# A change to a kernel

A Trainium2 kernel in raw Bass. Each change is traced through the code before it is run; then its result is given, and at the end why.

## The inputs

From the reference program:

~~~python
kernel_name = 'mk_gps_d2_gnn_r8_9f1b54'
~~~

The reference program's inputs, by name, type and shape:

~~~text
x: float32 [6250, 256]
src: int32 [206250]
dst: int32 [206250]
edge_type_16: int32 [206250]
L0_gnn_W: float32 [256, 256]
L0_gnn_attn_l: float32 [1, 8, 32]
L0_gnn_attn_r: float32 [1, 8, 32]
L0_gnn_bias: float32 [256]
L0_mix_Wqkv: float32 [256, 768]
L0_mix_Wproj: float32 [256, 256]
L0_mix_bproj: float32 [256]
L0_mix_ln_g: float32 [256]
L0_mix_ln_b: float32 [256]
L0_mix_Wg1: float32 [256, 64]
L0_mix_bg1: float32 [64]
L0_mix_Wg2: float32 [64, 256]
L0_mix_bg2: float32 [256]
L0_ffn_gamma: float32 [256]
L0_ffn_beta: float32 [256]
L0_ffn_Wr: float32 [256, 8]
L0_ffn_br: float32 [8]
L0_ffn_W1: float32 [8, 256, 512]
L0_ffn_b1: float32 [8, 512]
L0_ffn_W2: float32 [8, 512, 256]
L0_ffn_b2: float32 [8, 256]
L1_gnn_basis: float32 [8, 256, 256]
L1_gnn_comp: float32 [16, 8]
L1_gnn_root: float32 [256, 256]
L1_gnn_bias: float32 [256]
L1_mix_Wq: float32 [256, 256]
L1_mix_Wkv: float32 [512, 256]
L1_mix_Wproj: float32 [256, 256]
L1_mix_bproj: float32 [256]
L1_ffn_router_w: float32 [8, 256]
L1_ffn_w1: float32 [8, 256, 256]
L1_ffn_b1: float32 [8, 256]
L1_ffn_w2: float32 [8, 256, 256]
L1_ffn_b2: float32 [8, 256]
~~~

## The kernel

This version passes the check below. Parts that the changes do not touch are left out, as marked.

~~~python
from contextlib import ExitStack, contextmanager
import concourse.bass as bass
from concourse import mybir
P = 128
G = 8
R = 7
LAG = 4
GE = G * P
C = 256
KC = C // P
HEADS = 8
D = C // HEADS
REL = 16
NE = 8
U = 4
AHEAD = 3
BASE = 6
HW = D + 1
HC1 = HEADS * HW
HROW = HC1 + HEADS
MROW = HC1 + REL
# ... lines 22 to 32 left out
ds = bass.ds
# ... lines 34 to 74 left out
def normalise_stats(nc, name, src, mean, rstd, eps, NB, twice=False, width=C, rstd_twice=None, six=None):
# ... lines 76 to 79 left out
    with ExitStack() as c:
# ... lines 81 to 84 left out
        spread = c.enter_context(nc.sbuf_tensor(name + "_spread", [P, n, NB], F32))
        root = c.enter_context(nc.sbuf_tensor(name + "_root", [P, n, NB], F32))
        var_ready = c.enter_context(nc.semaphore(name + "_var_ready"))
        root_ready = c.enter_context(nc.semaphore(name + "_root_ready"))
        flat = six[:].rearrange("p b s -> p (b s)")
        with nc.Block() as block:
            @block.vector
            def _(v):
# ... lines 93 to 101 left out
                for q, (_, more, least) in enumerate(scales):
                    v.tensor_scalar(spread[:, q, :], tmp[:, 2, :], more / C, least, ALU.mult, ALU.add)
                v.drain()
                for q, (_, more, least) in enumerate(scales):
# ... lines 106 to 117 left out
def opening(nc, z, S, k, mean, rstd, rstd2, ratio, wqc):
# ... lines 119 to 125 left out
    with ExitStack() as c:
        sem = c.enter_context(semaphores(nc, "op_"))
        sb = lambda n, s, d=F32: c.enter_context(nc.sbuf_tensor("op_" + n, s, d))
# ... lines 129 to 163 left out
        row = sb("row", [P, 2, HROW])
# ... lines 165 to 168 left out
        of_bounds, of_weights, of_late, made, cvt, tab, tab2, tab3, ended = (sem(x) for x in (
            "of_bounds", "of_weights", "of_late", "made", "cvt", "tab", "tab2", "tab3", "ended"))
        held, used, begun = (sem(x) for x in ("held", "used", "begun"))
        x_in = [sem(f"x_in{q}") for q in range(len(spans))]
        ready, folding, folded, var_ready, root_ready, scaled = (sem(x) for x in (
            "ready", "folding", "folded", "var_ready", "root_ready", "scaled"))
        staged, turned, back, both, kept, rowed = (sem(x) for x in (
            "staged", "turned", "back", "both", "kept", "rowed"))
        stored = [sem("stored0"), sem("stored1")]
        turns_out = [sem(f"turns_out{u}") for u in range(4)]
        ints, others = hold[:, 0:z.COLS], hold[:, z.COLS:2 * z.COLS]
        turns = hold[:, 0:2 * z.ROWS * GE].rearrange("p (q n) -> p q n", q=2)
        with nc.Block() as block:
# ... lines 182 to 233 left out
            def _(p):
# ... lines 235 to 238 left out
                p.memset(k.ones[:], 1.0)
                p.iota(limit[:], [[0, 1]], base=0, channel_multiplier=P,
# ... lines 241 to 245 left out
                p.iota(iotas[:], [[1, P]], base=0, channel_multiplier=0)
                p.iota(k.pair_group[:], [[1, nch * P]], base=0, channel_multiplier=0)
                p.iota(gid[:], [[P, nch]], base=0, channel_multiplier=1,
                       allow_small_or_imprecise_dtypes=True)
                p.iota(blockno[:], [[1, NB - 1]], base=1, channel_multiplier=0,
                       allow_small_or_imprecise_dtypes=True)
                p.iota(place_i[:], [[0, 1]], base=0, channel_multiplier=1)
                p.iota(k.place[:], [[0, 1]], base=0, channel_multiplier=1,
                       allow_small_or_imprecise_dtypes=True).then_inc(made, 1)
                p.wait_ge(ready, 1)
# ... lines 256 to 263 left out
            def _(act):
# ... lines 265 to 276 left out
                for b in range(NB):
# ... lines 278 to 280 left out
                    act.activation(kn[:, b * C:(b + 1) * C], psK[:, b % 2, 0:C], ACT.Identity, scale=ratio[:, b:b + 1]
# ... lines 282 to 319 left out
            def _(v):
                v.memset(st[:], 1.0).then_inc(ready, 1)
# ... lines 322 to 332 left out
                def stats(q):
# ... lines 334 to 345 left out
                    for n, (more, least) in enumerate(scales):
                        v.tensor_scalar(spread[:, n, lo:hi], tmp[:, 2, lo:hi], more / C, least, ALU.mult, ALU.add)
                    v.drain()
                    for n, (more, least) in enumerate(scales):
# ... lines 350 to 369 left out
                v.tensor_copy(k.iota[:], iotas[:])
# ... lines 371 to 377 left out
                for b in range(NB):
# ... lines 379 to 384 left out
                    v.tensor_scalar(row[:, u, HC1:HROW], psH[:, u, C:C + HEADS], share, None, ALU.mult)
                    v.tensor_scalar(row[:, u, 0:HC1].rearrange("p (h w) -> p h w", w=HW)[:, :, 0:D],
# ... lines 387 to 412 left out
                    if b == rows_at:
                        v.wait_ge(held, 16)
                        v.tensor_tensor(hold[:], hold[:], parts[:].to_broadcast([P, z.CHUNKS * GE]), ALU.bitwise_and)
# ... lines 416 to 418 left out
                        v.tensor_scalar(k.pair_node[:], blocks[:], float(P), None, ALU.mult)
                        v.tensor_tensor(k.pair_group[:], k.pair_group[:], k.pair_block[:], ALU.subtract)
                        v.drain()
                        v.tensor_scalar(k.pair_group[:], k.pair_group[:], z.NGT - 1, None, ALU.min)
# ... lines 423 to 435 left out
        lowed, low_turned, low_known, low_spread, topped, top_turned, known, normed, normed_too, less, powered, summed = (
            sem(x) for x in ("lowed", "low_turned", "low_known", "low_spread", "topped", "top_turned", "known",
                             "normed", "normed_too", "less", "powered", "summed"))
        psC = psH
        types = hold[:, 0:z.COLS]
        with nc.Block() as block:
            @block.gpsimd
            def _(p):
                for b in range(NB):
                    if b % 3 == 2:
                        continue
                    if b >= 4:
                        p.wait_ge(summed, b - 3)
# ... lines 449 to 473 left out
            def _(pe):
# ... lines 475 to 484 left out
                pe.matmul(psT[:, 0, 0:2], k.ones[0:1, :], lowest[:], start=True, stop=True).then_inc(low_spread, 1)
                for b in range(NB):
# ... lines 487 to 495 left out
                    t.then_inc(summed, 1)
            @block.vector
            def _(v):
# ... lines 499 to 502 left out
                for kc in range(KC):
                    o = v.tensor_scalar(kcol[:, kc, :], k.ones[:], top[:, kc:kc + 1], None, ALU.mult)
# ... lines 505 to 513 left out
                for b in range(NB):
                    if b >= 4:
                        v.wait_ge(summed, b - 3)
# ... lines 517 to 521 left out
                    if b == 1:
                        v.wait_ge(low_spread, 1)
                        v.tensor_copy(k.least[:, 0:1], psT[:, 0, 0:1])
                        v.tensor_scalar(k.least[:, 1:2], psT[:, 0, 1:2], -1.0, None, ALU.mult)
                    if b == 4:
                        v.tensor_scalar(starts[:], starts[:], -BIG, None, ALU.mult).then_inc(begun, 1)
                    if b == 8:
                        v.wait_ge(held, 80)
                        v.tensor_copy(k.dstf[:], ints)
# ... lines 531 to 535 left out
        step, worked = sem("step"), sem("worked")
# ... lines 537 to 576 left out
def mix_out(nc, z, k, S, wqc, ratio):
# ... lines 578 to 581 left out
    with ExitStack() as c:
        sem = c.enter_context(semaphores(nc, "mo_"))
        sb = lambda n, s, d=F32: c.enter_context(nc.sbuf_tensor("mo_" + n, s, d))
# ... lines 585 to 593 left out
        bias = sb("bias", [P, 2, C])
# ... lines 595 to 602 left out
        of_first, of_weights, prepared, halved, joined, turned_bias, curve_ready, hidden, gelu, gated, sig, timed, projected, added, biased = (
            sem(x) for x in ("of_first", "of_weights", "prepared", "halved", "joined", "turned_bias", "curve_ready", "hidden", "gelu", "gated", "sig",
                             "timed", "projected", "added", "biased"))
        x_in = [sem(f"x_in{i}") for i in range(NQ)]
        saved = [sem(f"saved{u}") for u in range(4)]
# ... lines 608 to 610 left out
        loads = [(g2[:], S["L0_mix_Wg2"]),
                 (wp[:], rows_of(S["L0_mix_Wproj"])), (bias[:, 0, :], S["L0_mix_bproj"].partition_broadcast(P)),
                 (bias[:, 1, :], S["L0_gnn_bias"].partition_broadcast(P))]
# ... lines 614 to 619 left out
        with nc.Block() as block:
# ... lines 621 to 642 left out
            def _(p):
                p.wait_ge(joined, 1)
                for b in range(NB + 8):
                    if b % 8 == 2 and b // 8 < R:
                        fetch(p, k, k.h_dram, k.src_at, k.ring, k.gathered, b // 8)
                    if b < NB:
                        p.tensor_tensor(rows(b), rows(b), bias[:, 0, :], ALU.add).then_inc(biased, 1)
# ... lines 650 to 653 left out
            def _(act):
                def curve(i):
                    act.wait_ge(hidden, i + 1)
                    act.activation(hid[:, i % 2, 0:size(i)], psG[:, i % 2, 0:size(i)], ACT.Gelu, bias=bg[:, 0:1]
# ... lines 658 to 660 left out
                for i in range(NQ):
                    if i + 1 < NQ:
                        curve(i + 1)
                    for m in range(KC):
# ... lines 665 to 667 left out
                        act.activation(gate[:, m, 0:size(i)], psV[:, m, 0:size(i)], ACT.Tanh, bias=half[:, m:m + 1],
                                       scale=0.5).then_inc(sig, 1)
# ... lines 670 to 723 left out
            def _(v):
# ... lines 725 to 740 left out
                v.tensor_tensor(bias[:, 0, :], bias[:, 0, :], bias[:, 1, :], ALU.add).then_inc(joined, 1)
# ... lines 742 to 753 left out
def report_groups(nc, z, block, k, gathered, ready, room, freed, start, flags=None, flagged=None):
    @block.sync
    def _(sp):
# ... lines 757 to 766 left out
        for g in range(z.NGT):
# ... lines 768 to 771 left out
            sp.sem_inc(ready, 1)
            past = g - LAG
            if past >= 0:
                pair = sp.value_load(k.last_pair[0:1, past:past + 1], min_val=1, max_val=z.T)
                sp.wait_ge(freed, pair + start)
                sp.sem_inc(room, 1)
                if flags is not None and past % G == G - 1 and past // G + 2 < batches:
                    flags_of(past // G + 2)
def fetch(p, k, table, rows, ring, gathered, g):
    for j in range(G):
        p.indirect_dma_start(ring[:, (g % R) * G + j, :], None, table,
                             bass.IndirectOffsetOnAxis(ap=rows[:, g * G + j:g * G + j + 1], axis=0)
                             ).then_inc(gathered[g % R], 16)
def gather_groups(nc, z, block, k, table, rows, ring, gathered, room, go, begun=0):
    @block.gpsimd
    def _(p):
        for g in range(begun, z.NG):
            if g >= R:
                p.wait_ge(room, g - R + 1)
            p.sem_inc(go, 1)
            fetch(p, k, table, rows, ring, gathered, g)
class Ahead:
    def __init__(self, eng, c, name, table, lo, n, most):
        self.eng, self.table, self.lo, self.n, self.most = eng, table, lo, n, most
        self.regs = [c.enter_context(eng.register(f"{name}{q}")) for q in range(n)]
    def load(self, t):
        self.eng.load(self.regs, self.table[0:1, ds(t + self.lo, self.n)])
        self.values = [self.eng.snap(r, min_val=0, max_val=self.most) for r in self.regs]
    def at(self, d):
        return self.values[d - self.lo]
def one_of(eng, table, t, most):
    return eng.value_load(table[0:1, ds(t, 1)], min_val=0, max_val=most)
def done(t):
    return t + BASE + 1
def start_at(eng, value, *sems):
    for s in sems:
        eng.sem_inc(s, value)
def attention(nc, z, k, S, early):
    NB = z.NB
    with ExitStack() as c:
        sem = c.enter_context(semaphores(nc, "ga_"))
        sb = lambda n, s, d=F32: c.enter_context(nc.sbuf_tensor("ga_" + n, s, d))
        attend(nc, z, k, S)
        early.close()
        rows = k.xb[:].rearrange("p (b f) -> p b f", f=XW)
        heads = rows[:, :, 0:HC1].rearrange("p b (h w) -> p b h w", w=HW)
# ... lines 818 to 822 left out
        with nc.Block() as block:
            restored = [sem(f"restored{q}") for q in range(len(parts))]
# ... lines 825 to 830 left out
            def _(v):
# ... lines 832 to 834 left out
                for q, (lo, hi) in enumerate(parts):
                    n = hi - lo
                    v.drain()
                    v.tensor_tensor(mean[:, 0:n, :].rearrange("p b (h d) -> p b h d", d=D), heads[:, lo:hi, :, 0:D],
                                    rden[:, lo:hi, :].unsqueeze(3).to_broadcast([P, n, HEADS, D]), ALU.mult)
                    v.drain()
                    v.wait_ge(restored[q], 16)
                    v.tensor_tensor(rows[:, lo:hi, 0:C], mean[:, 0:n, :], xs[:, lo:hi, :], ALU.add)
def numbers(nc, k, sem, psN):
    with nc.Block() as block:
        @block.tensor
        def _(pe):
            pe.matmul(psN[:, 0:P], k.ones[0:1, :], k.iota[0:1, :], start=True, stop=True)
def spread_nodes(pe, k, psB, g, half):
    return pe.matmul(psB[:, half * 512:(half + 1) * 512], k.pick[:, ds(g % 64, 1)].to_broadcast([P, P]),
                     k.node_rows[:, ds(g // 64 * GE + half * 512, 512)], start=True, stop=True)
def attend(nc, z, k, S):
    A2 = 2 * HEADS
# ... lines 853 to 858 stand in the diff
        ring = k.ring
        flags = sb("flags", [GH, 2 * G * P], BF16)
        hot = sb("hot", [P, U, G, P])
        hot_t = sb("hot_t", [P, 2, GE], BF16)
        sta = sb("sta", [P, G, HEADS])
        scan = sb("scan", [GH, P])
        apart = sb("apart", [P, GE], BF16)
        here = sb("here", [P, z.NCH * P])
        ends = sb("ends", [P, G, HEADS])
        peaks = sb("peaks", [P, 2, G, HEADS], BF16)
        red = sb("red", [P, HEADS])
        both = sb("both", [P, 2, 2, G + 1, HEADS])
        own = sb("own", [P, HEADS])
        theirs = sb("theirs", [P, G, HEADS])
        split = sb("split", [P, z.NB * HEADS * PARTS], BF16)
        bent = sb("bent", [P, 2, G + 1, HEADS])
        arg = sb("arg", [P, 2, G + 1, HEADS])
        msg = sb("msg", [P, 2, G, MROW])
        psN = c.enter_context(nc.psum_tensor("ga_psN", [P, 512], F32))
        psW = c.enter_context(nc.psum_tensor("ga_psW", [P, 512], F32))
        psB = c.enter_context(nc.psum_tensor("ga_psB", [P, GE], F32))
# ... lines 880 to 885 stand in the diff
            "ready", "room", "go", "pe_go", "staged", "turned", "scanned", "spread", "spent", "marked"))
        shifts, args, weights, messages, summed = (
            sem(x) for x in ("shifts", "args", "weights", "messages", "summed"))
        psQ_v = psI[:, 2 * P:2 * P + GH].rearrange("p (j h) -> p j h", j=G)
# ... lines 890 to 896 stand in the diff
                rows = k.a12[:].rearrange("p (b a) -> p b a", a=A2)
                left = msg[:].rearrange("p u j f -> p (u j f)")[:, 0:z.NB * HEADS].rearrange("p (b h) -> p b h", h=HEADS)
                parts = split[:].rearrange("p (b h a) -> p b h a", h=HEADS, a=PARTS)
                v.tensor_scalar(rows[:, :, 0:HEADS], rows[:, :, HEADS:], 0.0, k.least[:, 0:1], ALU.mult, ALU.add)
                v.tensor_copy(parts[:, :, :, 2], rows[:, :, HEADS:])
                v.drain()
                v.tensor_copy(parts[:, :, :, 0], rows[:, :, 0:HEADS])
                v.tensor_tensor(left, rows[:, :, HEADS:], parts[:, :, :, 2], ALU.subtract)
                v.drain()
                v.tensor_tensor(parts[:, :, :, 1], rows[:, :, 0:HEADS], parts[:, :, :, 0], ALU.subtract)
                v.tensor_copy(parts[:, :, :, 3], left)
                v.drain()
                v.tensor_tensor(parts[:, :, :, 4], left, parts[:, :, :, 3], ALU.subtract)
                v.tensor_scalar(here[:], k.pair_node[:], k.place[:, 0:1], -1.0, ALU.add, ALU.mult)
        numbers(nc, k, sem, psN)
        with nc.Block() as block:
            report_groups(nc, z, block, k, gathered, ready, room, messages, BASE - 1, flags, flagged)
            gather_groups(nc, z, block, k, k.h_dram, k.src_at, ring, gathered, room, go, R)
            def slot(g):
                return (g % R) * G
            @block.scalar
# ... lines 918 to 923 stand in the diff
                    if not early or t + 1 >= 0:
# ... lines 925 to 937 stand in the diff
                        act.drain()
                        act.activation(hot_t[:, (u + 3) % 2, :], apart[:], ACT.Relu, bias=k.ones[:, 0:1], scale=-1.0
# ... lines 940 to 949 stand in the diff
                pe.sem_inc(summed, BASE)
                pe.sem_inc(spread, BASE - 4)
                def sum_up(t, u, part):
                    for j in part:
                        o = pe.matmul(psS[:, u % 2, 0:MROW], hot[:, u, j, :], msg[:, u % 2, j, :],
                                      start=j == 0, stop=j == G - 1)
                    return o
                def step(t, u, group, block_no):
                    early = isinstance(t, int)
                    now = t + BASE if early else pe.snap(t + BASE)
                    n0, n2, n3, n4 = (not early or t + q >= 0 for q in (0, 2, 3, 4))
                    if n0:
                        pe.wait_ge(messages, now)
                        sum_up(t, u, range(0, G // 2))
                    if n3:
                        pe.wait_ge(spent, now)
                        spread_nodes(pe, k, psB, group(3), 0)
                        spread_nodes(pe, k, psB, group(3), 1).then_inc(spread, 1)
                    if n2:
                        pe.wait_ge(shifts, now)
                        for j in range(G):
                            pe.matmul(psL_v[:, j, :, :], hot_t[:, u % 2, j * P:(j + 1) * P],
# ... lines 972 to 977 stand in the diff
                                pe.matmul(psX_v[:, j, :], ones, peaks[:, q, j, :], start=q == 0, stop=q == 1)
                    if n4:
                        pe.wait_ge(scanned, now)
                        pe.sem_inc(pe_go, 1)
                        pe.transpose(psI[:, 2 * P:2 * P + GH], scan[:], k.ident[0:GH, 0:GH])
                    pe.wait_ge(staged, now)
                    pe.sem_inc(pe_go, 1)
                    pe.transpose(psI[0:GH, 0:P], sta[:].rearrange("p j h -> p (j h)"), k.ident[:]).then_inc(turned, 1)
                    if n0:
                        sum_up(t, u, range(G // 2, G)).then_inc(summed, 1)
                for t in range(-5, U):
                    step(t, t % U, lambda d: one_of(pe, k.pair_group, max(t + d, 0), z.NGT - 1),
                         lambda d: one_of(pe, k.pair_block, max(t + d, 0), z.NB - 1))
                with pe.Fori(1, z.T // U) as i, ExitStack() as held:
                    groups = Ahead(pe, held, "pe_g", k.pair_group, 3, U, z.NGT - 1)
                    blocks = Ahead(pe, held, "pe_b", k.pair_block, 2, U, z.NB - 1)
# ... lines 994 to 998 left out
            def _(v):
                v.sem_inc(shifts, BASE - 3)
                v.sem_inc(marked, BASE - 4)
                v.sem_inc(scanned, BASE - 5)
                v.sem_inc(args, BASE - 2)
                v.sem_inc(messages, BASE - 1)
                def fade(t, u, b):
                    heads = k.xb[:, ds(b * XW, HC1)].rearrange("p (h w) -> p h w", w=HW)
                    v.tensor_tensor(heads, heads, w[:, u % 2, G, :].unsqueeze(2).to_broadcast([P, HEADS, HW]),
# ... lines 1008 to 1011 left out
                def step(t, u, group, block_no):
                    early = isinstance(t, int)
                    now = t + BASE if early else v.snap(t + BASE)
                    n0, n1, n2, n3 = (not early or t + q >= 0 for q in (0, 1, 2, 3))
                    before = not early or t >= 1
# ... lines 1017 to 1023 left out
                    v.wait_ge(turned, now)
                    if n3:
                        lasts = k.last[:, ds(group(3) * G, G)].unsqueeze(2).to_broadcast([P, G, HEADS])
# ... lines 1027 to 1035 left out
                    if n1:
                        v.tensor_tensor(both[:, s1, 0, 0:G, :], ring[:, ds(slot(group(1)), G), HC1:HROW], theirs[:],
# ... lines 1038 to 1041 left out
                    if n2:
                        v.scalar_tensor_tensor(own[:], red[:], k.least[:, 0:1], tops[:, 0:HEADS], ALU.add, ALU.max)
                        v.tensor_tensor(both[:, s2, 0, G, :], tops[:, 0:HEADS], tops[:, HEADS:], ALU.add)
                    if before:
                        fade(t - 1, u + 1, block_no(-1))
                    v.drain()
                    if n1:
                        v.scalar_tensor_tensor(bent[:], both[:, s1, :, :, :], SLOPE, both[:, s1, :, :, :], ALU.mult,
                                               ALU.max)
                    if n2:
                        v.tensor_copy(pieces[:, :, 0], own[:])
                    v.drain()
                    if n2:
                        v.tensor_tensor(pieces[:, :, 1], own[:], pieces[:, :, 0], ALU.subtract).then_inc(shifts, 1)
                    if n1:
                        v.tensor_tensor(arg[:, s1, :, :], bent[:, 0, :, :], bent[:, 1, :, :], ALU.subtract).then_inc(args, 1)
                    if n0:
# ... lines 1059 to 1066 stand in the diff
                    if before:
                        add_up(t - 1, u + 1, block_no(-1))
                    if n1:
                        g = group(1)
                        v.tensor_tensor(msg[:, s1, :, HC1:], psN[:, 0:REL].unsqueeze(1).to_broadcast([P, G, REL]),
                                        k.etf[:, ds(g * G, G)].unsqueeze(2).to_broadcast([P, G, REL]), ALU.is_equal)
                        v.wait_ge(weights, now)
                        v.scalar_tensor_tensor(
                            msg[:, s1, :, 0:HC1].rearrange("p j (h w) -> p j h w", w=HW),
                            w[:, s1, 0:G, :].unsqueeze(3).to_broadcast([P, G, HEADS, HW]), MOST,
                            ring[:, ds(slot(g), G), 0:HC1].rearrange("p j (h w) -> p j h w", w=HW),
                            ALU.min, ALU.mult).then_inc(messages, 1)
                for t in range(-4, U):
                    step(t, t % U, lambda d: one_of(v, k.pair_group, max(t + d, 0), z.NGT - 1),
                         lambda d: one_of(v, k.pair_block, max(t + d, 0), z.NB - 1))
                with v.Fori(1, z.T // U) as i, ExitStack() as held:
                    groups = Ahead(v, held, "dve_g", k.pair_group, 1, U + 3, z.NGT - 1)
# ... lines 1084 to 1090 left out
                fade(t, t, one_of(v, k.pair_block, t, z.NB - 1))
                v.drain()
                v.wait_ge(summed, t + 1 + BASE)
                add_up(t, t, one_of(v, k.pair_block, t, z.NB - 1))
class Later:
    pass
def relation_rows(nc, z, k, S, late):
# ... lines 1098 to 1100 left out
    with ExitStack() as c:
        sem = c.enter_context(semaphores(nc, "rr_"))
        sb = lambda n, s, d=F32: c.enter_context(nc.sbuf_tensor("rr_" + n, s, d))
# ... lines 1104 to 1109 left out
        bias = sb("bias", [P, 2, C])
# ... lines 1111 to 1126 left out
        of_keys, of_basis, of_late, ready, staged, turned, back, keyed, floored, powered, kept_keys, summed = (
            sem(x) for x in ("of_keys", "of_basis", "of_late", "ready", "staged", "turned", "back", "keyed",
                             "floored", "powered", "kept_keys", "summed"))
        saved = [sem("saved0"), sem("saved1")]
        late_loads = [
            (wv[:], rows_of(S["L1_mix_Wv_t"])), (wp[:], rows_of(S["L1_mix_Wproj_t"])),
            (late.wq[:], rows_of(S["L1_mix_Wq_t"])), (late.root[:], rows_of(S["L1_gnn_root"])),
            (bias[:, 0, :], S["L1_gnn_bias"].partition_broadcast(P)),
            (bias[:, 1, :], S["L1_mix_bproj"].partition_broadcast(P))]
        with nc.Block() as block:
# ... lines 1137 to 1153 left out
            def _(p):
                start_at(p, BASE, staged)
                p.wait_ge(ready, 1)
                for b in range(NB):
                    p.wait_ge(summed, done(b - 4))
# ... lines 1159 to 1161 left out
            def _(act):
                start_at(act, BASE, back, powered)
                def turn(b, u):
# ... lines 1165 to 1168 left out
                    act.nop()
                    act.copy(xt[:, u % 2, :], psT[:, u % 2, 0:C]).then_inc(back, 1)
                def raise_up(b, u):
                    act.wait_ge(floored, done(b))
                    act.nop()
                    act.activation(low[:, u % 2, :], low[:, u % 2, :], ACT.Exp).then_inc(powered, 1)
                def step(b, u):
                    turn(b + 2, u + 2)
                    raise_up(b + 1, u + 1)
# ... lines 1178 to 1183 left out
            def _(pe):
                start_at(pe, BASE, turned, keyed, summed)
                pe.wait_ge(ready, 1)
# ... lines 1187 to 1202 left out
                def context(b, u, last=False):
# ... lines 1204 to 1207 left out
                    t.then_inc(summed, 1)
                def step(b, u):
                    turn(b + 2, u + 2)
                    key(b + 1, u + 1)
                    context(b, u)
# ... lines 1213 to 1221 left out
            def _(v):
                start_at(v, BASE, floored, kept_keys)
                v.memset(zero[:], 0.0)
                v.memset(st[:], 1.0).then_inc(ready, 2)
# ... lines 1226 to 1240 left out
                def keep(b):
                    u = b % 2
                    v.wait_ge(powered, done(b))
                    v.wait_ge(summed, done(b - 2))
# ... lines 1245 to 1262 left out
        freed, parts, parts_in, step, worked = (sem(x) for x in (
            "freed", "parts", "parts_in", "step", "worked"))
        stored = [sem("stored0"), sem("stored1")]
        placed = [sem("placed0"), sem("placed1")]
        psD = psK
        with nc.Block() as block:
            @block.scalar
            def _(act):
                act.sem_inc(parts_in, 2)
                def body(b, u, i, last):
                    for q in range(YP):
# ... lines 1274 to 1277 left out
                        act.nop()
# ... lines 1279 to 1281 left out
            def _(pe):
                start_at(pe, BASE, freed)
                def body(b, u, i):
# ... lines 1285 to 1291 left out
                    pe.sem_inc(freed, 1)
# ... lines 1293 to 1321 left out
            def _(v):
                v.tensor_copy(cs[:], psC[:, :, 0:C + 2])
                v.drain()
                for kc in range(KC):
                    o = v.tensor_scalar(kcol[:, kc, :], k.ones[:], cs[:, kc, C:C + 1], None, ALU.mult)
# ... lines 1327 to 1340 left out
                v.tensor_tensor(bias[:, 0, :], bias[:, 0, :], bias[:, 1, :], ALU.add)
                v.tensor_scalar(share[:], rows[:, :, HC1:], 1.0, None, ALU.max)
                v.scalar_tensor_tensor(k.src_at[:], k.src_at[:], float(REL), k.etf[:], ALU.mult, ALU.add)
                v.drain()
                v.tensor_tensor(rows[:, :, 0:C], rows[:, :, 0:C], bias[:, 0, :].unsqueeze(1).to_broadcast([P, NB, C]),
# ... lines 1346 to 1371 left out
def relations(nc, z, k, S, late):
    NB = z.NB
    with ExitStack() as c:
        sem = c.enter_context(semaphores(nc, "rg_"))
        sb = lambda n, s, d=F32: c.enter_context(nc.sbuf_tensor("rg_" + n, s, d))
        ring = sb("ring", [P, R * G, C])
        hot = sb("hot", [P, 2, G, P])
# ... lines 1379 to 1387 left out
        psN = c.enter_context(nc.psum_tensor("rg_psN", [P, 512], F32))
# ... lines 1389 to 1392 left out
        gathered = [sem(f"gathered{s}") for s in range(R)]
        ready, room, go, spread, spent, looked, weighted, summed = (
            sem(x) for x in ("ready", "room", "go", "spread", "spent", "looked", "weighted", "summed"))
        placed, queried, floored, powered, scaled, turned, back, out, added = (sem("q_" + x) for x in (
# ... lines 1397 to 1399 left out
        w = psN[:, 2 * P:2 * P + G]
        iota = psN[:, 0:P].unsqueeze(1).to_broadcast([P, G, P])
        numbers(nc, k, sem, psN)
# ... lines 1403 to 1405 left out
        with nc.Block() as block:
            report_groups(nc, z, block, k, gathered, ready, room, summed, BASE)
            gather_groups(nc, z, block, k, k.y_dram, k.src_at, ring, gathered, room, go)
            @block.scalar
            def _(act):
                def body(i):
# ... lines 1412 to 1414 left out
                    act.nop()
                    act.activation(low[:], low[:], ACT.Exp).then_inc(powered, 1)
                    act.wait_ge(turned, i)
                    act.nop()
                    act.copy(xq[:], psE[:, 0:C]).then_inc(back, 1)
                act.sem_inc(out, 1)
# ... lines 1421 to 1423 left out
            def _(pe):
                pe.sem_inc(looked, BASE - 2)
                pe.sem_inc(summed, BASE)
                pe.sem_inc(spread, BASE - 4)
# ... lines 1428 to 1434 left out
                def turn(i):
                    pe.wait_ge(scaled, i)
                    pe.sem_inc(go, 1)
# ... lines 1438 to 1449 left out
                def step(t, u, group, block_no, mine, i=None):
                    early = isinstance(t, int)
                    now = t + BASE if early else pe.snap(t + BASE)
                    if i is not None and u == 3:
                        turn(i)
                    if not early or t >= 0:
                        pe.wait_ge(weighted, now)
                        pe.wait_ge(ready, mine + 1)
                        rows = ring[:, ds((mine % R) * G, G), :]
                        for j in range(G):
                            o = pe.matmul(psS[:, u % 2, 0:C], hot_w[:, u % 2, j, :], rows[:, j, :],
                                          start=j == 0, stop=j == G - 1)
                        o.then_inc(summed, 1)
                    if i is not None and u == 0:
                        query(i)
                    if not early or t + 2 >= 0:
                        for j in range(G):
                            o = pe.matmul(psL_v[:, u % 2, j, :, :], hot_t[:, u % 2, j * P:(j + 1) * P],
                                          share[:, ds(block_no(2) * 3 * REL, 3 * REL)], start=True, stop=True)
                        o.then_inc(looked, 1)
                    if i is not None and u == 3:
                        finish(i)
                    if not early or now > 0:
                        pe.wait_ge(spent, now)
                    spread_nodes(pe, k, psB, group(4), 0)
                    spread_nodes(pe, k, psB, group(4), 1).then_inc(spread, 1)
                for t in range(-4, U):
                    step(t, t % U, lambda d: one_of(pe, k.pair_group, t + d, z.NGT - 1),
                         lambda d: one_of(pe, k.pair_block, t + d, z.NB - 1),
                         one_of(pe, k.pair_group, t, z.NGT - 1) if t >= 0 else None)
                for lo, hi, more in ((1, last, True), (last, full, False)):
                    with pe.Fori(lo, hi) as i, ExitStack() as held:
                        groups = Ahead(pe, held, f"per_g{lo}_", k.pair_group, 4, U, z.NGT - 1)
# ... lines 1483 to 1485 left out
                        for u in range(U):
                            step(i * U + u, u, lambda d: groups.at(u + d), lambda d: blocks.at(u + d),
                                 one_of(pe, k.pair_group, i * U + u, z.NGT - 1), i if more else None)
            @block.vector
            def _(v):
                v.sem_inc(weighted, BASE - 1)
                v.sem_inc(spent, BASE - 4)
                v.sem_inc(added, 1)
# ... lines 1494 to 1510 left out
                def scale(i):
                    q = qf[:].rearrange("p (h d) -> p h d", d=D)
                    v.tensor_tensor(q, q, den[:].unsqueeze(2).to_broadcast([P, HEADS, D]), ALU.mult
# ... lines 1514 to 1519 left out
                def step(t, u, group, block_no, i=None, more=False, late_add=False):
                    early = isinstance(t, int)
                    now = t + BASE if early else v.snap(t + BASE)
                    n1, n2, n3 = (not early or t + q >= 0 for q in (1, 2, 3))
                    if n1:
                        v.wait_ge(looked, now)
                        if more and u == 1:
                            floor(i)
                        v.tensor_tensor(picked[:], psL_v[:, (u + 1) % 2, :, :, :],
                                        rel[:, (u + 1) % 2, :, :].unsqueeze(2).to_broadcast([P, G, 3, REL]), ALU.mult)
                        v.scalar_tensor_tensor(
                            hot[:, (u + 1) % 2, :, :], iota, k.pair_node[:, ds(t + 1, 1)],
                            k.dstf[:, ds(group(1) * G, G)].unsqueeze(2).to_broadcast([P, G, P]), ALU.add, ALU.is_equal)
                    if more and u == 1:
                        query(i)
                    if more and u == 2:
                        gather(i)
                    v.drain()
                    if n1:
                        v.tensor_reduce(w, picked[:].rearrange("p j q r -> p j (q r)"), AX.X, ALU.add)
                    if n2:
                        v.tensor_tensor(rel[:, u % 2, :, :], psN[:, 0:REL].unsqueeze(1).to_broadcast([P, G, REL]),
                                        k.etf[:, ds(group(2) * G, G)].unsqueeze(2).to_broadcast([P, G, REL]),
                                        ALU.is_equal)
                    if more and u == 1:
                        measure(i)
                    if more and u == 2:
                        bound(i)
                    if not early or t >= 1:
                        v.wait_ge(summed, now)
                        add_up(t - 1, u + 1, block_no(-1))
                    if late_add and u == 0:
                        add(i)
                    v.drain()
                    if more and u == 2:
                        scale(i)
                    if n1:
                        v.tensor_tensor(hot_w[:, (u + 1) % 2, :, :], hot[:, (u + 1) % 2, :, :], w.unsqueeze(2).to_broadcast([P, G, P]),
                                        ALU.mult).then_inc(weighted, 1)
                    if n3:
                        v.wait_ge(spread, now)
                        v.tensor_scalar(hot_t[:, (u + 3) % 2, :], psB[:], k.pair_node[:, ds(t + 3, 1)], k.place[:, 0:1],
                                        ALU.subtract, ALU.is_equal).then_inc(spent, 1)
                for t in range(-3, U):
                    step(t, t % U, lambda d: one_of(v, k.pair_group, max(t + d, 0), z.NGT - 1),
                         lambda d: one_of(v, k.pair_block, max(t + d, 0), z.NB - 1))
                for lo, hi, more, late_add in ((1, 2, True, False), (2, last, True, True), (last, last + 1, False, True),
                                               (last + 1, full, False, False)):
                    with v.Fori(lo, hi) as i, ExitStack() as held:
                        groups = Ahead(v, held, f"rel_g{lo}_", k.pair_group, 1, U + 1, z.NGT - 1)
# ... lines 1570 to 1576 left out
                v.wait_ge(summed, t + 1 + BASE)
                add_up(t, t, one_of(v, k.pair_block, t, z.NB - 1))
# ... lines 1579 to 1603 left out
        sb = lambda n, s, d=F32: c.enter_context(nc.sbuf_tensor(name + n, s, d))
# ... lines 1605 to 1607 left out
def route(nc, z, k, name, plan, mean, rstd, routed, br, gamma, beta, probs, weights, loaded):
    NB = z.NB
    with ExitStack() as c:
        sem = c.enter_context(semaphores(nc, name + "r_"))
        sb = lambda n, s, d=F32: c.enter_context(nc.sbuf_tensor(name + n, s, d))
# ... lines 1613 to 1621 left out
        both = sb("both", [P, NB, NE])
# ... lines 1623 to 1639 left out
        got, staged, turned, back, logits, e_arg, e_done, chosen, counted = (sem(x) for x in (
# ... lines 1641 to 1647 left out
        with nc.Block() as block:
# ... lines 1649 to 1655 left out
            def _(act):
                start_at(act, BASE, back)
                act.wait_ge(got, 16 * len(loads))
                def body(b, u, i, last):
                    act.wait_ge(turned, done(b))
                    act.wait_ge(logits, done(b - 2))
                    act.nop()
                    for kc in range(KC):
# ... lines 1664 to 1666 left out
                        else:
                            o = act.activation(*x, ACT.Identity, bias=cols[:, 1, kc:kc + 1],
                                               scale=cols[:, 0, kc:kc + 1])
# ... lines 1670 to 1672 left out
                act.nop()
                act.activation(ex[:], ex[:], ACT.Exp).then_inc(e_done, 1)
            @block.tensor
            def _(pe):
                start_at(pe, BASE, turned, logits)
# ... lines 1678 to 1696 left out
                pe.matmul(psA[:, 0:NB * NE], k.ones[:], flat(both), start=True, stop=True).then_inc(counted, 1)
            @block.vector
            def _(v):
                start_at(v, BASE, staged)
# ... lines 1701 to 1709 left out
                wide = lambda t: t.unsqueeze(2).to_broadcast([P, NB, NE])
                number = k.iota[:, 0:NE].unsqueeze(1).to_broadcast([P, NB, NE])
# ... lines 1712 to 1714 left out
                if br is not None:
                    v.tensor_tensor(lg[:], psG_v, brow[:].unsqueeze(1).to_broadcast([P, NB, NE]), ALU.add)
# ... lines 1717 to 1731 left out
                for q in range(2):
# ... lines 1733 to 1741 left out
                    v.tensor_tensor(one[:, q, :, :], number, wide(who[:]), ALU.is_equal)
# ... lines 1743 to 1769 left out
                for q, (lo, hi) in enumerate(plan.blocks):
                    v.tensor_tensor(full[:, :, 0:hi - lo],
                                    count[:, q, :].unsqueeze(2).to_broadcast([P, NE, hi - lo]),
                                    k.iota[:, 0:hi - lo].unsqueeze(1).to_broadcast([P, NE, hi - lo]), ALU.is_gt)
# ... lines 1774 to 1776 left out
                    v.tensor_tensor_scan(ends[:, q, :], k.ones[:, 0:NE], tiles[:, q, :], 0.0, ALU.mult, ALU.add)
# ... lines 1778 to 1780 left out
                for q, (lo, hi) in enumerate(plan.tiles):
                    v.tensor_tensor(passed[:, lo:hi, :], ends[0:1, q, :].unsqueeze(1).to_broadcast([1, hi - lo, NE]),
                                    k.iota[0:1, 0:hi - lo].unsqueeze(2).to_broadcast([1, hi - lo, NE]), ALU.is_le)
                v.drain()
                for q, (lo, hi) in enumerate(plan.blocks):
                    v.scalar_tensor_tensor(upto[:, :, lo:hi],
                                           tiles[:, q, :].unsqueeze(2).to_broadcast([P, NE, hi - lo]), float(P),
# ... lines 1788 to 1801 left out
def experts(nc, z, k, name, mean, rstd, w1d, b1d, w2d, b2d, routed, br, gamma, beta, tokens, probs, six=None, result=None):
# ... lines 1803 to 1805 left out
    with ExitStack() as c:
        sem = c.enter_context(semaphores(nc, name))
        sb = lambda n, s, d=F32: c.enter_context(nc.sbuf_tensor(name + n, s, d))
# ... lines 1809 to 1820 left out
        loaded, written = sem("loaded"), sem("written")
# ... lines 1822 to 1834 left out
        got, rowed, turned, back, hidden, summed, curved, h_turned, h_back, outs, y_made, mixed = (
            sem(n) for n in ("got", "rowed", "turned", "back", "hidden", "summed", "curved", "h_turned", "h_back",
                             "outs", "y_made", "mixed"))
        sent, x_in, y_out, y_in = ([sem(f"{n}{u}") for u in range(4)] for n in ("sent", "x_in", "y_out", "y_in"))
# ... lines 1839 to 1843 left out
        with nc.Block() as block:
# ... lines 1845 to 1858 left out
                    def step(i, u):
                        load(loads_of, i, u)
                        if not is_first(i, LAG):
                            store(stores_of, i - LAG, (u - LAG) % 4)
# ... lines 1863 to 1899 left out
            def _(act):
                start_at(act, BASE, back, curved, h_back)
# ... lines 1902 to 1914 left out
                def curve(i, u):
                    act.wait_ge(summed, done(i))
# ... lines 1917 to 1923 left out
                def step(j, u):
                    turned_x(j + 2, u + 2)
                    curve(j + 1, u + 1)
                    turned_h(j, u)
# ... lines 1928 to 1935 left out
            def _(pe):
# ... lines 1937 to 1947 left out
                def hide(i, u):
                    e = expert(pe, i)
                    pe.wait_ge(back, done(i))
                    pe.wait_ge(summed, done(i - 2))
# ... lines 1952 to 1970 left out
                def step(j, u):
                    turn_x(j + 2, u + 2)
                    hide(j + 1, u + 1)
                    turn_h(j, u)
                    if not is_first(j, 1):
                        out(j - 1, u - 1)
# ... lines 1977 to 1988 left out
            def _(v):
# ... lines 1990 to 1999 left out
                def bias_h(i, u):
# ... lines 2001 to 2003 left out
                    v.tensor_tensor(hid[:, u % 2, :], psH[:, u % 2, 0:HID], b1[:, ds(e * HID, HID)], ALU.add
                                    ).then_inc(summed, 1)
# ... lines 2006 to 2027 left out
                def step(j, u):
                    bias_h(j + 1, u + 1)
                    if not is_first(j, 1):
                        bias_y(j - 1, u - 1)
# ... lines 2032 to 2050 left out
def graph_network(nc, S, out):
# ... lines 2052 to 2055 left out
    with ExitStack() as c:
        sb = lambda n, s, d=F32: c.enter_context(nc.sbuf_tensor(n, s, d))
        k.xb = sb("xb", [P, NB * XW])
        k.ident = sb("ident", [P, P])
        k.iota = sb("iota", [P, P])
        k.ones = sb("ones", [P, P])
        k.before = sb("before", [P, P])
# ... lines 2063 to 2067 left out
        k.dstf = sb("dstf", [P, z.COLS])
# ... lines 2069 to 2071 left out
        k.pair_group = sb("pair_group", [1, z.NCH * P], I32)
        k.pair_node = sb("pair_node", [P, z.NCH * P])
# ... lines 2074 to 2091 left out
        k.least = held.enter_context(nc.sbuf_tensor("least", [P, 2], F32))
        k.last = held.enter_context(nc.sbuf_tensor("last", [P, z.COLS], BF16))
        with nc.sbuf_tensor("wqc", [P, KC, C], F32) as wqc:
            opening(nc, z, S, k, mean, rstd, rstd2, ratio, wqc)
            early = ExitStack()
            ahead = early.enter_context(semaphores(nc, "gf_"))
            k.gathered = [ahead(f"gathered{s}") for s in range(R)]
            k.ring = early.enter_context(nc.sbuf_tensor("ga_ring", [P, R * G, HROW], F32))
# ... lines 2100 to 2103 left out
        with nc.sbuf_tensor("six", [P, NB, 6], F32) as six:
# ... lines 2105 to 2122 left out
def _layouts(x, src, dst, edge_type_16, w):
# ... lines 2124 to 2126 left out
    far = 1 << 20
# ... lines 2128 to 2171 left out
    S = {"n_edges": src.shape[0]}
    for name, a in arrays.items():
        S[name] = nc.dram_tensor(name, a.shape, _mybir.dt.from_np(a.dtype), kind="ExternalInput").ap()
# ... lines 2175 to 2178 left out
~~~

## The check

Each version is built for the chip and then run in the instruction-level simulator with its race detector on. The run must end, and the outputs must be finite and agree with the reference within bounds. A version can fail by a data race, a semaphore race, a deadlock, NaN or inf, wrong values, a read of memory that it has not written, or a refusal by the build. The simulator fills memory that was never written with NaN and refuses most reads of bytes that still belong to an earlier tile.

## Change 1, to the kernel above

~~~diff
--- before.py
+++ after.py
@@ -853,6 +853,8 @@
     PARTS = 5
     LW = HEADS * PARTS
     GH = G * HEADS
+    PART = 2
+    VG = G - PART
     with ExitStack() as c:
         sem = c.enter_context(semaphores(nc, "ga_"))
         sb = lambda n, s, d=F32: c.enter_context(nc.sbuf_tensor("ga_" + n, s, d))
@@ -880,6 +882,9 @@
         psI = c.enter_context(nc.psum_tensor("ga_psI", [P, 512], F32))
         psX = c.enter_context(nc.psum_tensor("ga_psX", [P, 512], F32))
         psS = c.enter_context(nc.psum_tensor("ga_psS", [P, 2, 512], F32))
+        far = sb("far", [P, PART])
+        apart_e = sb("apart_e", [P, PART, P], BF16)
+        marked_too = sem("m_marked_too")
         gathered = k.gathered
         flagged = [sem(f"flagged{s}") for s in range(2)]
         ready, room, go, pe_go, staged, turned, scanned, spread, spent, marked = (sem("m_" + x) for x in (
@@ -890,7 +895,7 @@
         psX_v = psX[:, 0:GH].rearrange("p (j h) -> p j h", j=G)
         psL_v = psX[:, P:P + G * LW].rearrange("p (j h a) -> p j h a", j=G, a=PARTS)
         w = psW[:, 0:2 * (G + 1) * HEADS].rearrange("p (u j h) -> p u j h", u=2, j=G + 1)
-        iota = psN[:, 0:P].unsqueeze(1).to_broadcast([P, G, P])
+        iota = psN[:, 0:P].unsqueeze(1).to_broadcast([P, VG, P])
         with nc.Block() as block:
             @block.vector
             def _(v):
@@ -918,6 +923,7 @@
             def _(act):
                 act.sem_inc(weights, BASE - 2)
                 act.sem_inc(spent, BASE - 3)
+                act.sem_inc(marked_too, BASE - 4)
                 def step(t, u, group):
                     early = isinstance(t, int)
                     now = t + BASE if early else act.snap(t + BASE)
@@ -925,13 +931,24 @@
                         act.wait_ge(args, now)
                         act.nop()
                         act.activation(w[:, (u + 1) % 2, :, :], arg[:, (u + 1) % 2, :, :], ACT.Exp).then_inc(weights, 1)
-                    act.wait_ge(ready, group + 1)
+                    act.wait_ge(ready, group(5) + 1)
                     if not early or now > 0:
                         act.wait_ge(turned, now)
                     act.nop()
-                    act.activation(sta[:], ring[:, ds(slot(group), G), HC1:HROW], ACT.Identity, bias=k.least[:, 1:2]
+                    act.activation(sta[:], ring[:, ds(slot(group(5)), G), HC1:HROW], ACT.Identity, bias=k.least[:, 1:2]
                                    ).then_inc(staged, 1)
                     if not early or t + 3 >= 0:
+                        if not early or t >= 0:
+                            act.wait_ge(summed, now)
+                        act.nop()
+                        act.activation(far[:], k.dstf[:, ds(group(3) * G + VG, PART)], ACT.Identity,
+                                       bias=k.pair_node[:, ds(t + 3, 1)], scale=-1.0)
+                        act.drain()
+                        for q in range(PART):
+                            act.activation(apart_e[:, q, :], psN[:, 0:P], ACT.Square, bias=far[:, q:q + 1])
+                        act.drain()
+                        act.activation(hot[:, (u + 3) % U, VG:G, :], apart_e[:], ACT.Relu, bias=k.ones[:, 0:1],
+                                       scale=-1.0).then_inc(marked_too, 1)
                         act.wait_ge(spread, now)
                         act.nop()
                         act.activation(apart[:], psB[:], ACT.Square, bias=here[:, ds(t + 3, 1)])
@@ -940,10 +957,10 @@
                                        ).then_inc(spent, 1)
                 most = z.NGT - 1
                 for t in range(-5, U):
-                    step(t, t % U, one_of(act, k.pair_group, t + 5, most))
+                    step(t, t % U, lambda d: one_of(act, k.pair_group, max(t + d, 0), most))
                 with act.Fori(1, z.T // U) as i:
                     for u in range(U):
-                        step(i * U + u, u, one_of(act, k.pair_group, i * U + (u + 5), most))
+                        step(i * U + u, u, lambda d: one_of(act, k.pair_group, i * U + (u + d), most))
             @block.tensor
             def _(pe):
                 pe.sem_inc(turned, BASE - 5)
@@ -972,6 +989,7 @@
                                       split[:, ds(block_no(2) * LW, LW)], start=True, stop=True)
                     if n3:
                         pe.wait_ge(marked, now)
+                        pe.wait_ge(marked_too, now)
                         for j in range(G):
                             ones = hot[:, (u + 3) % U, j, :].bitcast(BF16).rearrange("p (n h) -> p n h", h=2)[:, :, 1]
                             for q in range(2):
@@ -1059,8 +1077,8 @@
                         v.wait_ge(summed, now)
                     if n3:
                         v.scalar_tensor_tensor(
-                            hot[:, (u + 3) % U, :, :], iota, k.pair_node[:, ds(t + 3, 1)],
-                            k.dstf[:, ds(group(3) * G, G)].unsqueeze(2).to_broadcast([P, G, P]), ALU.add, ALU.is_equal
+                            hot[:, (u + 3) % U, 0:VG, :], iota, k.pair_node[:, ds(t + 3, 1)],
+                            k.dstf[:, ds(group(3) * G, VG)].unsqueeze(2).to_broadcast([P, VG, P]), ALU.add, ALU.is_equal
                         ).then_inc(marked, 1)
                     v.tensor_tensor_scan(scan[:], flags[:, ds((group(4) % (2 * G)) * P, P)], psI[0:GH, 0:P], -BIG,
                                          ALU.add, ALU.max).then_inc(scanned, 1)
~~~

### Trace

1. The hunks, in order.
 - Constants `PART = 2` and `VG = G - PART`, which is 6.
 - New buffers `far` [P,2] F32 and `apart_e` [P,2,P] BF16, and a new semaphore `marked_too`.
 - `iota`, a view of PSUM `psN`, shrinks from [P,8,P] to [P,6,P].
 - ScalarE adds `sem_inc(marked_too, BASE - 4)`. Its `group` argument becomes a function, called with 5 and 3.
 - ScalarE gets a new block: wait on `summed`, one Identity, a drain, two Squares, a drain, and a Relu into `hot[:, (u + 3) % U, VG:G, :]` that increments `marked_too`.
 - The call sites pass lambdas.
 - TensorE adds `pe.wait_ge(marked_too, now)`.
 - VectorE writes only columns 0:VG of `hot`.

2. Shapes and values. VectorE tests `iota + pair_node == dstf`. ScalarE forms `far = -1.0 * dstf + pair_node`, then `Square(iota + far)`, then `Relu(1 - square)`. With node offset 5 and far = -5, the square is 0 and the result is 1. With far = -4 the square is 1 and the result is 0. A larger distance gives a negative argument and 0. BF16 rounding of the square keeps any nonzero integer square at 1 or above, and a padding value near `1 << 20` squares to about 2^40, which is finite. Columns 6 and 7 of group(3) are `group(3) * G + VG`, length 2, inside the 8 columns VectorE used to read. The output [P,2,P] matches `apart_e`. VectorE's 0:6 and ScalarE's 6:8 cover all eight columns without overlap.

3. Are the operands legal? `far[:, q:q+1]`, `k.pair_node[:, ds(t + 3, 1)]` and `k.ones[:, 0:1]` are [P,1] F32 bias columns in SBUF. ScalarE may read PSUM, so `psN[:, 0:P]` is allowed. Identity, Square, Relu and Exp all occur in this scalar program already. The F32 output of the Relu goes to SBUF. `k.dstf` and `k.pair_node` are written in `opening`, and `psN` in `numbers`, both in blocks that end before this one. The new memory is 8 + 512 bytes per partition. A total cannot be formed from the printed lines.

4. Is ScalarE's own chain ordered? `far` is written, then `act.drain()`, then read by the Squares. A second `act.drain()` precedes the Relu that reads `apart_e`. On the next trip `far` is rewritten after the earlier Squares were drained. `apart_e` is rewritten only after the drain that follows the new `far` and the drain before the Relu into `hot_t`. Both reuse directions close.

5. Does ScalarE overwrite a `hot` slot still being read? Pair t+3 goes to slot (t+3)%4, last used by pair t-1. TensorE starts with `pe.sem_inc(summed, BASE)`, 6, and the second half of `sum_up` for pair s leaves s+7. ScalarE at step t waits for t+6, the value left by pair t-1.
 - At t=0 it writes slot 3 for the first time, and 6 is already the start value.
 - At t=1 it writes slot 0 after summed reaches 7, so pair 0 is finished.
 - At t=10 it waits for 16, left by pair 9, which owned slot 1, and 13%4 is 1.
 - At t=-3, -2 and -1 the slots 0, 1 and 2 are fresh, so the skipped wait is harmless.
 The peak matmuls on the same slot come earlier on TensorE than that pair's `sum_up`. The Trainium skill states that matmuls complete in program order on TensorE, so this one semaphore covers both.

6. Does TensorE see the two new columns? `marked_too` starts at 2. ScalarE increments it first at t=-3, giving 3. TensorE enters n3 at t=-3 with now = 3. After scalar step s the value is s+6, and TensorE at step t needs t+6, so the same step's Relu must have completed. The increment sits on the Relu itself. `sum_up` for that pair comes three steps later on the same engine. The read is covered for every pair, and the last trip, t = T-1, follows the same formula. Only ScalarE increments this semaphore, and TensorE alone increments `summed`, so no different increment can satisfy either wait early.

7. Can the new waits form a cycle? TensorE step t runs: messages (vector step t-1), first half of the sums, spent (scalar step t-1), spread, shifts, marked and marked_too (step t), scanned, staged, turned, then summed. Scalar step t runs: args (vector step t), ready, turned (TensorE step t-1), staged, summed (TensorE step t-1), marked_too, and only then `spread` of TensorE step t.
 Apart from `ready`, which ScalarE waited for before the change too, every item needed for marked_too at t comes from TensorE step t-1 or vector step t's `args`. Vector emits `args` before its own `summed` wait, and its `weights` wait needs scalar work placed ahead of the new block. `spread` is issued by TensorE before it waits on `marked_too`. At t=0, with all values at 6, TensorE can proceed. No cycle appears.

8. Do indices and loops hold? Scalar calls give group(5) for `ready` and `sta`, as before: at t=-5 `max(t + 5, 0)` is 0, and at t=3 it is 8. In the loop it is `i * U + (u + 5)`. group(3) is called only from t=-3, where the index is 0. The lambdas are invoked inside the same iteration, so late binding of `t`, `u` or `i` does no harm. The scalar loop body now has about twelve `value_load` calls instead of four, each used at once. Nothing printed shows a register limit being reached.

9. PSUM bank question: `psN` is one [P,512] F32 bank. VectorE reads it for `hot` and for the relation one-hot in `msg`; ScalarE now reads it in the Squares. At step t both wait for the same `summed` value, then read without order between them, so overlap is likely. No write to `psN` is shown after `numbers`, so neither read can return changed bytes by a data dependency. The Trainium skill, however, lists a ScalarE read against a VectorE read of one bank and quadrant as a collision on the chip, with wrong data possible. Whether the check's race detector reports two reads of a bank is not shown by these lines. This question therefore does not close for silicon; for the simulator it remains the one open risk, since memory races need a write.

10. Weighing. Arithmetic, coverage of `hot`, slot reuse, visibility and wait order all close. The riskiest new memory write is the Relu into `hot[..., VG:G, :]`, closed by `act.wait_ge(summed, now)` before it and `pe.wait_ge(marked_too, now)` after it. The sole remaining fault candidate is the unordered pair of reads of `psN`'s bank. The forecast is that the version passes, with a bank-conflict report as the main alternative.

Verdict before the run: it passes the check (chance of passing: 70 in 100).

### Result

The version failed with a data race.

~~~text
PsumBankConflict: PSUM bank conflict (core 0): DVE READ(ga_psN) and the earlier Activation READ(ga_psN) both use PSUM bank 0, partitions 0-31, and nothing orders them: the earlier instruction is Activation instruction #195 and engine DVE is only synchronized with Activation instructions through #191.
Prior Instruction I-11988 : ACT Activation out=[dt.bfloat16@ga_apart_e_set+128:[[256, 128], [1, 128]]] in=[dt.float32@ga_psN_set:[[512, 128], [1, 128]], dt.float32@ga_far_set+1:[[2, 128], [1, 1]], 1, 0] func=ActivationFunctionType.Square 
Current Instruction I-14484 : DVE TensorScalarPtr out=[dt.float32@ga_hot_set:[[4096, 128], [1, 768]]] in=[dt.float32@ga_psN_set:[[512, 128], [0, 6], [1, 128]], dt.float32@pair_node_set:[[384, 128], [1, 1]], dt.float32@dstf_set:R[DVE_tmp_14489][[1624, 128], [1, 6], [0, 128]]] op0=AluOpType.add reverse0=False op1=AluOpType.is_equal reverse1=False apply_transpose=False is_tensor_scalar_addr=False is_scalar_tensor_tensor=True is_tensor_tensor_scan=False negate_second_output=False  update:S[ga_m_marked]++1
~~~

## Trying a fix

Step 9 found it: DVE's `hot` read of `ga_psN` and Activation #195, the Square into `apart_e`, meet in bank 0, partitions 0-31; DVE is synchronized only through #191. The Squares need the same numbers outside PSUM: `k.iota`, from which `numbers` builds `psN`, without new waits.

~~~diff
--- before.py
+++ after.py
@@ -946,5 +946,5 @@
                         act.drain()
                         for q in range(PART):
-                            act.activation(apart_e[:, q, :], psN[:, 0:P], ACT.Square, bias=far[:, q:q + 1])
+                            act.activation(apart_e[:, q, :], k.iota[:], ACT.Square, bias=far[:, q:q + 1])
                         act.drain()
                         act.activation(hot[:, (u + 3) % U, VG:G, :], apart_e[:], ACT.Relu, bias=k.ones[:, 0:1],
~~~

With the Squares reading SBUF, ScalarE no longer touches `psN`, so only VectorE reads that bank in the loop. `k.iota` is [P, P] F32, filled in `opening` from an iota with `channel_multiplier=0`, so every partition holds 0 to 127. No space or count changes. The remaining risks are a left-out line that rewrites `k.iota`, or a race that the first message hid; the slot and wait arithmetic of the trace makes both unlikely. Chance of passing: 88 in 100.

The patched version passed the check.

The run confirms that the Squares may take `k.iota[:]` in place of `psN`: the check passes, though the patched version was not run on a chip. The patch cures the fault: on the printed lines, ScalarE leaves that bank to VectorE. It adds no wait, and gives up neither the overlap nor a part of the change.

## Why change 1 failed

Two engines may not access one PSUM bank and quadrant at once, reads included; the message applies this and the Trainium skill's PSUM page states it. That page measured colliding ScalarE and VectorE reads raising the error and mostly returning wrong data, so such an overlap could spoil the result on a chip too; this kernel was not run on one. Before the change, no printed ScalarE line in this block read `psN`.

The trace in hindsight. Step 9 reached the exact pair, and said rightly that the printed lines do not show whether the race detector reports two reads of a bank. It then weighed the risk by "memory races need a write", a rule that a bank conflict does not follow. It had already cited the page that lists read against read as a collision, and had found no order between the two reads, so a failure was the better forecast.

Step 9 also says that at step t "both wait for the same `summed` value". At t=-3, the step of the reported DVE read (its `pair_node` operand stands at column 0), neither engine waits: ScalarE's wait stands under `if not early or t >= 0`, VectorE's under `if n0:`. From t=0 both wait, and, as step 9 says, nothing then puts one read after the other.

Step 10 inherits the error by ranking an unordered bank access as an alternative to a pass. The arithmetic of steps 2, 5 and 6 holds on recount, and the patched version passes with those lines' waits unchanged.

To carry over. When a change gives an engine a new access to a PSUM bank, read or write, look for waits, direct or through other engines, that order it against every other engine's access to that bank and quadrant; two unordered reads by different engines are a conflict even if nobody writes.
